# A change to a kernel

A Trainium2 kernel in raw Bass. Each change is traced through the code before it is run; then its result is given, and at the end why.

## The inputs

From the reference program:

~~~python
kernel_name = 'mk_cond_seq_d4_seqx_r4_2608f1'
~~~

The reference program's inputs, by name, type and shape:

~~~text
x: float32 [32, 64, 256]
cond_1024: float32 [32, 256]
mask_BxS_bf0: bool [32, 64]
L0_cond_w_adaln1: float32 [512, 256]
L0_cond_b_adaln1: float32 [512]
L0_cond_w_adaln2: float32 [512, 256]
L0_cond_b_adaln2: float32 [512]
L0_cond_wq: float32 [256, 256]
L0_cond_bq: float32 [256]
L0_cond_wk: float32 [256, 256]
L0_cond_bk: float32 [256]
L0_cond_wv: float32 [256, 256]
L0_cond_bv: float32 [256]
L0_cond_wo: float32 [256, 256]
L0_cond_bo: float32 [256]
L0_cond_w1: float32 [1024, 256]
L0_cond_b1: float32 [1024]
L0_cond_w2: float32 [256, 1024]
L0_cond_b2: float32 [256]
L1_cond_norm1_w: float32 [256]
L1_cond_norm1_b: float32 [256]
L1_cond_norm2_w: float32 [256]
L1_cond_norm2_b: float32 [256]
L1_cond_adaln1_W: float32 [256, 768]
L1_cond_adaln1_b: float32 [768]
L1_cond_adaln2_W: float32 [256, 768]
L1_cond_adaln2_b: float32 [768]
L1_cond_in_proj_W: float32 [256, 1024]
L1_cond_conv_w: float32 [512, 1, 4]
L1_cond_conv_b: float32 [512]
L1_cond_x_proj_W: float32 [512, 80]
L1_cond_dt_proj_W: float32 [16, 512]
L1_cond_dt_proj_b: float32 [512]
L1_cond_A_log: float32 [512, 32]
L1_cond_Dp: float32 [512]
L1_cond_out_proj_W: float32 [512, 256]
L1_cond_w1: float32 [256, 384]
L1_cond_w2: float32 [256, 384]
L1_cond_w3: float32 [384, 256]
L2_cond_Wqkv: float32 [256, 768]
L2_cond_Wproj: float32 [256, 256]
L2_cond_bproj: float32 [256]
L2_cond_W1: float32 [256, 1024]
L2_cond_b1: float32 [1024]
L2_cond_W2: float32 [1024, 256]
L2_cond_b2: float32 [256]
L2_cond_g1: float32 [256]
L2_cond_be1: float32 [256]
L2_cond_g2: float32 [256]
L2_cond_be2: float32 [256]
L2_cond_Wada: float32 [256, 1536]
L2_cond_bada: float32 [1536]
L3_cond_adaln_mamba_w: float32 [256, 768]
L3_cond_adaln_mamba_b: float32 [768]
L3_cond_adaln_mlp_w: float32 [256, 768]
L3_cond_adaln_mlp_b: float32 [768]
L3_cond_mlp_w1: float32 [256, 512]
L3_cond_mlp_w2: float32 [256, 512]
L3_cond_mlp_w3: float32 [512, 256]
L3_cond_fwd_in_w: float32 [256, 1024]
L3_cond_fwd_xproj_w: float32 [512, 640]
L3_cond_fwd_dt_bias: float32 [512]
L3_cond_fwd_A_log: float32 [512, 64]
L3_cond_fwd_D: float32 [512]
L3_cond_fwd_out_w: float32 [512, 256]
L3_cond_bwd_in_w: float32 [256, 1024]
L3_cond_bwd_xproj_w: float32 [512, 640]
L3_cond_bwd_dt_bias: float32 [512]
L3_cond_bwd_A_log: float32 [512, 64]
L3_cond_bwd_D: float32 [512]
L3_cond_bwd_out_w: float32 [512, 256]
~~~

## The kernel

This version passes the check below. Parts that the changes do not touch are left out, as marked.

~~~python
import itertools
from contextlib import ExitStack
import numpy as np
import concourse.bass as bass
from concourse import mybir
P = 128
D = 256
KC = D // P
BATCH, SEQ = 32, 64
TOKENS = BATCH * SEQ
T = 512
NBLK = TOKENS // T
BB = T // SEQ
# ... lines 14 to 19 left out
DC = DI // P
SCALED = 3
EPS = 1e-5
SITES_AHEAD = 6
# ... lines 24 to 38 left out
VCONV = _at
NVEC = _at + 16
SITES = [
# ... lines 42 to 54 left out
SCALE, SHIFT, GATE = range(3)
# ... lines 56 to 61 left out
DIRS = ("fwd_", "bwd_")
# ... lines 63 to 66 left out
DECAYS = {1: 6, 3: 7}
INPUTS = 3
# ... lines 69 to 76 stand in the diff
    return 2 <= r < RUNS and r % 2 == 0
def copier(r, name):
# ... lines 79 to 145 left out
        self.at, t, self.stride = {}, 0, stride
# ... lines 147 to 153 left out
    def read(self, name, later):
        return self.piece(name, self.at[name][1] - 1) + later
# ... lines 156 to 169 left out
def pipe_steps1():
    pe, act, dve, pool = [], [], [], []
    for r in range(-1, RUNS + 1):
# ... lines 173 to 184 left out
        if head and r % 2 == 0:
            a += ["silu_x"]
        if norms:
            a += ["square"] if not (first and gated) else []
            v += ["mean", "normed"]
            g += ["scaled", "skip0", "h", "skip1"] if r % 2 else ["scaled", "h"]
        if head and r % 2 == 0:
            a += ["bc"]
        if r == RUNS:
            a += ["var", "rstd"]
        ups = [f"up{j}" for j in range(HIDDEN1)] if gated else []
        if gated:
            a += ["gate0", "square", "gate1", "gate2"] if first else [f"gate{j}" for j in range(HIDDEN1)] + ["silu_g"]
        if not first:
            v += ups
# ... lines 200 to 208 stand in the diff
            v += [f"dt{j}" for j in range(DC)]
            g += ["product0", "product1"]
# ... lines 211 to 214 left out
        if head:
            a += ["bt", "dtx0", "dtx1"] + (["silu_z"] if 0 <= r and r % 2 == 0 else [])
            v += ["dtx2", "dtx3"]
        for to, names in ((act, a), (dve, v), (pool, g)):
            to += [f"{n}@{r}" for n in names]
    return pe, act, dve, pool
def pipe_steps3():
    pe, act, dve, pool = [], [], [], []
    for r in range(-1, RUNS):
# ... lines 224 to 244 left out
        to = a if copier(r, "in") == "act" else v
# ... lines 246 to 255 left out
        if head:
            to = a if copier(r, "dt") == "act" else v
# ... lines 258 to 264 left out
        for to, names in ((act, a), (dve, v), (pool, g)):
# ... lines 266 to 289 left out
        now, mlp, nxt = 0 <= i < NBLK, i >= 1, i < NBLK
# ... lines 291 to 353 left out
def build(nc, a, out, c_rows):
# ... lines 355 to 358 left out
    with ctx:
# ... lines 360 to 365 left out
        MOD = SPENT[:, 256:].rearrange("p (s k c b) -> p s k c b", s=len(SITES), k=3, c=KC)
        VEC = sb("vectors", [P, NVEC])
# ... lines 368 to 381 left out
        WORK = sb("work", [P, 21504])
        PS = ctx.enter_context(nc.psum_tensor("psum", [P, 8, T], f32))
# ... lines 384 to 397 left out
        S = region(WORK, 14336, PAIRS, HEADS, SEQ)
# ... lines 399 to 413 left out
        Z1, XS1, XC1 = (region(WORK, o, DC, T) for o in (1024, 3072, 5120))
# ... lines 415 to 481 left out
        ADA, at = {}, 0
# ... lines 483 to 489 left out
        def vec(name, c):
            return ZERO[:, 0:1] if name is None else VEC[:, VCOL[name] + c:VCOL[name] + c + 1]
# ... lines 492 to 498 left out
        mods_psum = sem("mods_psum")
        mods_done = sem("mods_done")
# ... lines 501 to 527 left out
        def _(sp):
            def load(dst, src, s):
# ... lines 530 to 675 left out
        def _(pe):
            def pipeline(l):
# ... lines 678 to 680 left out
                def made(engine, name):
                    pe.wait_ge(st[engine].semaphore, st[engine].lead(name))
# ... lines 683 to 744 left out
                def beside1(r):
                    product, turn, by = jobs_of(r)
                    head, ends = r < RUNS - 1, r >= 2 and r % 2 == 0
                    norm1, gated = r % 2 == 1 and head, r >= 3 and r % 2 == 1 or r == RUNS
# ... lines 749 to 776 left out
                    def up():
                        for j in range(HIDDEN1):
                            yield from product(f"up{j}", [by("dve", f"up{j}")], chunk(WM1["w2"], j), h2)
# ... lines 780 to 866 left out
                def held_down(r, product, by):
                    def gelus_made(k):
                        if k == 0:
                            pe.wait_ge(mods_done, len(SITES))
# ... lines 871 to 970 left out
                yield
                if l - 1 in HELD:
# ... lines 973 to 979 stand in the diff
                    for s, j in pl.adds.get(q, ()):
# ... lines 981 to 996 left out
            def attention(l, following, preceding=None):
                st = steps[l]
                mine = st["pe"]
                def made(engine, name):
                    pe.wait_ge(st[engine].semaphore, st[engine].lead(name))
# ... lines 1002 to 1006 left out
                def site_sums(s, bank):
                    site = SITES[s]
                    claim(bank, (mods_copied, s - 1) if s in FIRST_SITES else (mods_done, s + 1))
                    pe.wait_ge(dma_ada[site["w"]], 16)
                    for kind, first in enumerate((site["scale"], site["shift"], site["gate"])):
                        if first is None:
                            continue
                        for c in range(KC):
                            o = (kind * KC + c) * BATCH
                            for k in range(KC):
                                last = nc.tensor.matmul(
                                    PS[:, bank, o:o + BATCH], ADA[site["w"]][:, k, (first + c) * P:(first + c + 1) * P],
                                    (CSILU if site["silu"] else COND)[:, k, :], start=(k == 0), stop=(k == KC - 1))
                    last.then_inc(mods_psum, 1)
# ... lines 1021 to 1023 left out
                for i in range(-1 if l == 0 else 0, NBLK + 1):
# ... lines 1025 to 1027 left out
                    def ahead(second, last):
                        name = second if l == 0 else last
                        while i == NBLK and name and pipe[l + 1]["pe"].next < pipe[l + 1]["pe"].place[f"{name}@-1"]:
                            next(following)
# ... lines 1032 to 1100 left out
                    def up(*chunks):
                        for j in chunks:
                            if j == 0:
                                made("dve", f"ln2_h@{i}")
                            product(f"up{j}", (6, 7, 5)[j % 3], by("act", f"gelu{j}"),
                                    [W1A[:, k, j * P:(j + 1) * P] for k in range(KC)], [H2[:, k, :] for k in range(KC)])
# ... lines 1107 to 1136 left out
                    ahead("in1", "in1")
                    if mlp:
                        if l == 0 and i == 1:
                            pe.wait_ge(dma_mlp0, 16 * 2)
                        if l == 2 and i == 1:
# ... lines 1142 to 1149 stand in the diff
                    if now:
                        for c in range(KC):
                            project("q", c, 0, 2 + c)
                    if l == 0 and i < 0:
                        site_sums(1, 1)
                    ahead("in3", "in3")
                    if mlp:
# ... lines 1157 to 1163 stand in the diff
                        made("act", f"q1@{i}")
                        score(0)
# ... lines 1166 to 1172 left out
                    if now:
                        score(1)
# ... lines 1175 to 1181 stand in the diff
                        score(2)
                        turn(0)
                    others(4)
                    behind("down0")
                    if mlp:
                        up(4)
                    if now:
# ... lines 1189 to 1195 stand in the diff
                    if now:
                        turn(1)
# ... lines 1198 to 1204 stand in the diff
                    if mlp:
                        down(0, 1)
# ... lines 1207 to 1215 left out
                    if now:
                        for c, bank in enumerate((7, 3)):
# ... lines 1218 to 1229 left out
        def _(act):
            f = nc.scalar.activation
            EXP_LN, GELU, SILU, SOFTPLUS = 6, 10, 18, 24
            def tables(which):
                act.add_instruction(mybir.InstLoadActFuncSet(
                    name=nc.get_next_instruction_name(), engine=act.engine, act_func_set_id=which, ins=[], outs=[]))
# ... lines 1236 to 1238 left out
            def pipeline(l):
                pl, st, ss, buf = PIPES[l], pipe[l], scan_sems[l], AHEAD[l]
                mine = st["act"]
                def made(engine, name):
                    act.wait_ge(st[engine].semaphore, st[engine].lead(name))
# ... lines 1244 to 1258 left out
                def deviation(r, plan, rstd, done):
                    yield plan.read("var", 0 if l == 1 and r % 2 else 2)
                    made("pe", f"var@{r}")
                    f(rstd, rstd, ACT.Ln, bias=EPSC[:, 0:1]).then_inc(done("var"), 1)
                    made("act", f"var@{r}")
                    f(rstd, rstd, ACT.Exp, scale=-0.5).then_inc(done("rstd"), 1)
                def gate(r, tensor, at, last, name, done, copied="act"):
                    yield at
                    made(copied, f"{last}@{r}")
                    tables(SILU)
                    f(tensor, tensor, ACT.Silu).then_inc(done(name), 1)
# ... lines 1270 to 1280 stand in the diff
                        made("pe", f"dtx{t}@{r}")
                        f(buf["dtx"][(r + 1) % 2][:, t, :], bank[f"dtx{t}"], ACT.Copy).then_inc(done(f"dtx{t}"), 1)
                def beside1(r):
                    plan, bank, done = jobs_of(r)
                    head, ends = r < RUNS - 1, r >= 2 and r % 2 == 0
                    norm1, gated = r % 2 == 1 and head, r >= 3 and r % 2 == 1 or r == RUNS
# ... lines 1287 to 1298 stand in the diff
                        f(TAP1[:, j % 2, 0, :], bank[f"in{j}"], ACT.Copy).then_inc(done(f"raw{j}"), 1)
                    def taps(j):
                        yield plan.read(f"in{j}", 6)
                        made("dve", f"conv{j}_3@{r}")
                        if j < DC - 1:
                            raw(j)
                        far, near = TAP1[:, j % 2, 0, :], TAP1[:, j % 2, 1, :]
                        made("act", f"raw{j}@{r}")
                        at = VCONV + j * 4
                        f(near, far, ACT.Copy, scale=VEC[:, at + 1:at + 2]).then_inc(done(f"near{j}"), 1)
                        made("act", f"near{j}@{r}")
                        f(far, far, ACT.Copy, scale=VEC[:, at:at + 1]).then_inc(done(f"far{j}"), 1)
                    def low_rank():
                        yield plan.read("bc", 0 if norm1 else 2)
                        made("pe", f"bc@{r}")
                        if r >= 0:
                            act.wait_ge(crow_out[1], 16 * (r + 1))
                        f(XDBL[0:80, :], bank["bc"][0:80, :], ACT.Copy).then_inc(done("bc"), 1)
# ... lines 1317 to 1331 left out
                    if gated:
                        for j in range(HIDDEN1):
                            yield plan.read(f"gate{j}", 0 if norm1 else 2)
                            made("pe", f"gate{j}@{r}")
                            f(SG1(r)[:, j, :], bank[f"gate{j}"], ACT.Copy).then_inc(done(f"gate{j}"), 1)
                            if norm1 and j == 0:
                                yield from square(r, plan, done)
                        if not norm1:
                            yield from gate(r, SG1(r), plan.read("gate2", 4), "gate2", "silu_g", done)
                    if r < RUNS and norms:
                        yield from deviation(r, plan, bank["var"], done)
# ... lines 1343 to 1351 stand in the diff
                        yield from low_rank()
                    if head:
                        yield from softplus(r, plan, done)
                    if head:
                        yield plan.read("bt", -2 if norm1 else 2)
                        made("pe", f"bt@{r}")
                        if r < 0:
                            act.wait_ge(dma_nil, 16)
                        elif r >= 1:
                            act.wait_ge(diagonal_out[1], 16 * r)
                        f(buf["b"][(r + 1) % 2], bank["bt"][:, 0:TT * 80].rearrange(
                            "p (t n) -> p t n", t=TT)[:, :, 16:48], ACT.Copy).then_inc(done("bt"), 1)
# ... lines 1364 to 1366 left out
                def beside3(r):
# ... lines 1368 to 1402 left out
                    if head:
                        made(copier(r, "in"), f"in3@{r}")
                        f(XS3, XS3, ACT.Silu).then_inc(done("silu_x"), 1)
# ... lines 1406 to 1409 left out
                    if head:
                        if copier(r, "dt") == "act":
                            for j in range(DC):
                                yield plan.read(f"dt{j}", 1)
                                made("pe", f"dt{j}@{r}")
                                f(buf["dt"][(r + 1) % 2][:, j, :], bank[f"dt{j}"], ACT.Identity,
                                  bias=vec(f"L3_cond_{DIRS[(r + 1) % 2]}dt_bias", j)).then_inc(done(f"dt{j}"), 1)
# ... lines 1417 to 1421 left out
                        f(BCROW, bank["bc"], ACT.Copy).then_inc(done("bc"), 1)
# ... lines 1423 to 1426 left out
                        f(buf["b"][(r + 1) % 2], bank["bt"][:, 0:TT * 64].rearrange("p (t n) -> p t n", t=TT),
                          ACT.Copy).then_inc(done("bt"), 1)
                        yield from scaled_inputs(r, plan, bank, done)
                beside = beside1 if l == 1 else beside3
                def finish():
                    def done(name):
                        return mine.sem(name)
# ... lines 1434 to 1441 left out
                    for i in range(2):
                        made("pe", f"var_{i}")
                        f(RSTD_L[:, HALF[i]], PS[:, 4 + i, 0:T // 2], ACT.Ln, bias=EPSC[:, 0:1]).then_inc(done(f"var_{i}"), 1)
                        made("act", f"var_{i}")
                        f(RSTD_L[:, HALF[i]], RSTD_L[:, HALF[i]], ACT.Exp, scale=-0.5).then_inc(done(f"rstd_{i}"), 1)
# ... lines 1447 to 1450 left out
                def decay_of(q):
# ... lines 1452 to 1464 left out
                    f(seqs[:, :, lo:lo + SEQ - 1], dts[:, :, lo:lo + SEQ - 1], ACT.Exp,
                      scale=rate).then_inc(ss["decay_ready"], 1)
                def scale_input(s, t):
# ... lines 1468 to 1475 left out
                    weight = buf["b"][r % 2][:, t, n:n + 1]
# ... lines 1477 to 1486 left out
                    elif not loaded:
                        f(buf["diagonal"][:, s // 2 % 2, s % 2, :], IDENT[:, :], ACT.Copy,
                          scale=weight).then_inc(ss["scaled_ready"], 1)
                yield from beside(-1)
                yield
                if l - 1 in HELD:
                    act.wait_ge(steps[l - 1]["pe"].semaphore, steps[l - 1]["pe"].lead(f"up{MLP // P - 1}@{NBLK}"))
                    act.wait_ge(mods_psum, len(SITES))
# ... lines 1495 to 1514 left out
            def attention(l, following, preceding=None):
                cfg, st = ATTN[l], steps[l]
                mine = st["act"]
                tables(EXP_LN)
                for i in range(-1 if l == 0 else 0, NBLK + 1):
                    now, mlp, nxt = 0 <= i < NBLK, i >= 1, i < NBLK
                    def made(engine, name):
                        act.wait_ge(st[engine].semaphore, st[engine].lead(f"{name}@{i}"))
                    def done(name):
                        return mine.sem(f"{name}@{i}")
                    def ahead(second, last):
                        name = second if l == 0 else last
                        while i == NBLK and name and pipe[l + 1]["act"].next < pipe[l + 1]["act"].place[f"{name}@-1"]:
                            next(following)
# ... lines 1529 to 1534 stand in the diff
                            f(dst[:, c, :], PS[:, bank + c, :], ACT.Identity,
                              bias=vec(cfg["b" + name], c)).then_inc(done(f"{name}{c}"), 1)
                    def square(name, centred, to):
                        made("dve", f"{name}_centred")
                        f(to, centred, ACT.Square).then_inc(done(f"{name}_square"), 1)
                    def rsqrt(name, bank, rstd):
                        made("pe", f"{name}_var")
                        f(rstd, PS[:, bank, :], ACT.Ln, bias=EPSC[:, 0:1]).then_inc(done(f"{name}_var"), 1)
                        made("act", f"{name}_var")
                        f(rstd, rstd, ACT.Exp, scale=-0.5).then_inc(done(f"{name}_rstd"), 1)
# ... lines 1545 to 1551 left out
                    def site_copied(s, bank):
                        if l or i:
                            return
                        act.wait_ge(mods_psum, s + 1)
                        for kind, first in ((SHIFT, SITES[s]["shift"]), (GATE, SITES[s]["gate"]), (SCALE, SITES[s]["scale"])):
                            for c in range(KC):
                                o = (kind * KC + c) * BATCH
                                last = f(MOD[:, s, kind, c, :], PS[:, bank, o:o + BATCH], ACT.Identity,
                                         bias=vec(SITES[s]["b"], first + c))
# ... lines 1561 to 1568 left out
                    def outputs(p):
                        made("pe", f"av{p}")
                        for c in range(KC):
# ... lines 1572 to 1591 stand in the diff
                        square("next", NEXT_A[0], NEXT_A[1])
                    behind("rstd")
# ... lines 1594 to 1600 left out
                    if nxt:
                        rsqrt("next", 4, NEXT_A[2])
# ... lines 1603 to 1610 stand in the diff
                        site_copied(2, 5)
                        turned(0)
# ... lines 1613 to 1619 stand in the diff
                        turned(1)
                        exps(3)
# ... lines 1622 to 1628 left out
                    if i == 1:
# ... lines 1630 to 1633 left out
                        f(rates, rates, ACT.Copy, scale=-1.0)
# ... lines 1635 to 1643 left out
        def _(dve):
# ... lines 1645 to 1649 left out
            def pipeline(l):
                pl, st, ss, buf = PIPES[l], pipe[l], scan_sems[l], AHEAD[l]
                mine = st["dve"]
                def made(engine, name):
                    dve.wait_ge(st[engine].semaphore, st[engine].lead(name))
# ... lines 1655 to 1658 left out
                def by_sequence(ap):
                    return ap.rearrange("p (b s) -> p b s", s=SEQ)
                def zero_first(q):
                    col = SEQ - 1 if q // pl.steps % 2 else 0
                    v.memset(by_sequence(buf["decay"][q % DECAYS[l]])[:, :, col:col + 1], 0.0).then_inc(ss["zeroed"], 1)
                def gated(r, plan, bank, done, name, total, c, b, site):
# ... lines 1665 to 1668 left out
                    v.tensor_tensor(product, product, gate, ALU.mult).then_inc(done(name), 1)
                    yield plan.read(name, 4)
                    made("dve", f"{name}@{r}")
                    v.tensor_tensor(x, x, bank[name], ALU.add).then_inc(done(total), 1)
                def tail(r, plan, bank, done, yt, z, z_made, b, between=()):
# ... lines 1674 to 1680 left out
                    for i in range(TT):
# ... lines 1682 to 1687 left out
                        v.tensor_tensor(YG[:, :, tokens], by_chunk(bank[f"ytb{i}"]), z[:, :, tokens],
                                        ALU.mult).then_inc(done(f"ytb{i}"), 1)
# ... lines 1690 to 1697 left out
                def normed(r, plan, bank, done):
# ... lines 1699 to 1701 left out
                    v.tensor_tensor(XC, XC, bank["var"].unsqueeze(1).broadcast_to([P, KC, T]),
                                    ALU.mult).then_inc(done("normed"), 1)
                def rectify(r, plan, bank, done, bias):
                    for j in range(DC):
# ... lines 1706 to 1709 left out
                        v.tensor_scalar(buf["dt"][(r + 1) % 2][:, j, :], bank[f"dt{j}"], vec(bias, j), None,
# ... lines 1711 to 1716 left out
                def convolve(r, plan, bank, done, j):
                    x = by_sequence(bank[f"in{j}"])
                    totals = {"conv": by_sequence(XS1[:, j, :]), "back": by_sequence(XC1[:, j, :])}
# ... lines 1720 to 1728 stand in the diff
                        if (d, shift) == ("conv", 0):
                            v.tensor_scalar(XS1[:, j, :], bank[f"in{j}"], weight, bias, ALU.mult,
                                            ALU.add).then_inc(done(f"conv{j}_0"), 1)
                            continue
                        if (d, shift) == ("back", 0):
                            v.tensor_scalar(totals[d][:, :, SEQ - 1:SEQ], x[:, :, SEQ - 1:SEQ], weight, bias, ALU.mult,
                                            ALU.add).then_inc(done(f"back{j}_0"), 1)
                            continue
                        before = {("back", 1): f"conv{j}_0", ("conv", 1): f"back{j}_1"}
                        made("dve", before.get((d, shift), f"{d}{j}_{shift - 1}") + f"@{r}")
                        inside = slice(0, SEQ - shift) if d == "back" else slice(shift, SEQ)
                        of = x[:, :, shift:SEQ] if d == "back" else x[:, :, 0:SEQ - shift]
# ... lines 1741 to 1746 stand in the diff
                    norm1, mlp = r % 2 == 1 and head, r >= 3 and r % 2 == 1 or r == RUNS
                    norms = ends or r % 2 == 1 and r > 0
                    nb = (r + 1) // 2 % NBLK if r % 2 else r // 2 - 1
                    if r == 0:
                        x = X[:, :, (NBLK - 1) * T:NBLK * T]
                        for c in range(KC):
                            yield plan.read(f"down{c}", 3)
                            made("pe", f"down{c}@{r}")
                            v.scalar_tensor_tensor(out=x[:, c, :], in0=bank[f"down{c}"], scalar=vec(ATTN[0]["b2"], c),
                                                   in1=x[:, c, :], op0=ALU.add, op1=ALU.add).then_inc(done(f"end{c}"), 1)
                    if ends:
                        yield from tail(r, plan, bank, done, YT1(r), Z1, f"silu_z@{r - 2}", nb)
# ... lines 1759 to 1765 stand in the diff
                        for j in range(HIDDEN1):
                            yield plan.read(f"up{j}", 3)
                            made("pe", f"up{j}@{r}")
                            made("act", f"silu_g@{r}")
                            v.tensor_tensor(GLU1(r)[:, j, :], SG1(r)[:, j, :], bank[f"up{j}"],
                                            ALU.mult).then_inc(done(f"up{j}"), 1)
# ... lines 1772 to 1785 left out
                def beside3(r):
# ... lines 1787 to 1810 left out
                    if closes(r):
                        for j in range(DC):
# ... lines 1813 to 1815 left out
                            v.tensor_tensor(GLU3[:, j, :], SG3[:, j, :], bank[f"up{j}"],
                                            ALU.mult).then_inc(done(f"up{j}"), 1)
# ... lines 1818 to 1825 left out
                def finish():
                    b = NBLK - 1
                    def done(name):
                        return mine.sem(name)
# ... lines 1830 to 1833 left out
                    def residual(name, total, i, bank, site):
# ... lines 1835 to 1838 left out
                        v.tensor_tensor(product, product, gate, ALU.mult).then_inc(done(f"{name}_{i}"), 1)
                        made("dve", f"{name}_{i}")
                        x = X[:, :, b * T + i * T // 2:b * T + (i + 1) * T // 2]
                        v.tensor_tensor(x, x, halved(PS[:, bank, :]), ALU.add).then_inc(done(f"{total}_{i}"), 1)
# ... lines 1843 to 1860 left out
                    for i in range(2):
                        made("act", f"rstd_{i}")
                        made("pool", f"scaled_{i}")
                        v.tensor_tensor(XC_L[:, :, HALF[i]], XC_L[:, :, HALF[i]],
                                        RSTD_L[:, HALF[i]].unsqueeze(1).broadcast_to([P, KC, T // 2]),
                                        ALU.mult).then_inc(done(f"normed_{i}"), 1)
                    for i in range(2):
                        made("pe", f"up_{i}")
                        made("act", f"silu_g_{i}")
                        v.tensor_tensor(GLU_L[:, :, HALF[i]], SG_L[:, :, HALF[i]], bank_pair(2 + 2 * i),
                                        ALU.mult).then_inc(done(f"up_{i}"), 1)
                    for i in range(2):
                        residual("down", "end", i, 6 + i, 7)
                yield from beside(-1)
                for q in range(DECAYS[l]):
                    zero_first(q)
                yield
                for q in range(pl.scans):
                    s, j = divmod(q, DC)
# ... lines 1880 to 1887 left out
                    v.tensor_tensor_scan(buf["ring"][s % RING][:, along, j], buf["decay"][q % DECAYS[l]][:, along],
                                         PS[:, 4 + q % LOOKAHEAD, along], 0.0, ALU.mult,
# ... lines 1890 to 1905 left out
            def attention(l, following, preceding=None):
# ... lines 1907 to 1915 left out
                def site_made(s, bank):
                    s_, b_ = SITES[s], PS[:, bank, :]
                    if s in FIRST_SITES:
                        dve.wait_ge(mods_copied, s - 1)
                    else:
                        dve.wait_ge(mods_psum, s + 1)
                    for kind, first in () if s in FIRST_SITES else ((SHIFT, s_["shift"]), (GATE, s_["gate"]), (SCALE, s_["scale"])):
                        if first is None:
                            continue
                        c = VCOL[s_["b"]] + first
                        v.tensor_tensor(MOD[:, s, kind, :, :],
                                        b_[:, kind * KC * BATCH:(kind + 1) * KC * BATCH].rearrange(
                                            "p (c n) -> p c n", c=KC),
                                        VEC[:, c:c + KC].unsqueeze(2).broadcast_to([P, KC, BATCH]), ALU.add)
                    dve.drain()
                    v.tensor_scalar(MOD[:, s, SCALE, :, :], MOD[:, s, SCALE, :, :], 1.0, None,
                                    ALU.add).then_inc(mods_done, 1)
                    dve.drain()
                    if s_["norm"]:
                        wcol, bcol = (VEC[:, VCOL[n]:VCOL[n] + KC].unsqueeze(2).broadcast_to([P, KC, BATCH])
                                      for n in s_["norm"])
                        product = TMP_A[:, 0:KC * BATCH].rearrange("p (c n) -> p c n", c=KC)
                        v.tensor_tensor(product, MOD[:, s, SCALE, :, :], bcol, ALU.mult)
                        dve.drain()
                        v.tensor_tensor(MOD[:, s, SHIFT, :, :], MOD[:, s, SHIFT, :, :], product, ALU.add)
                        v.tensor_tensor(MOD[:, s, SCALE, :, :], MOD[:, s, SCALE, :, :], wcol, ALU.mult)
                        dve.drain()
# ... lines 1943 to 1945 left out
                for i in range(-1 if l == 0 else 0, NBLK + 1):
                    now, mlp, nxt = 0 <= i < NBLK, i >= 1, i < NBLK
                    upcoming = 2 * l if i + 1 < NBLK else 2 * l + 2
                    def made(engine, name, at=i):
                        dve.wait_ge(st[engine].semaphore, st[engine].lead(f"{name}@{at}"))
                    def done(name):
                        return mine.sem(f"{name}@{i}")
                    def ahead(second, last):
                        name = second if l == 0 else last
                        while i == NBLK and name and pipe[l + 1]["dve"].next < pipe[l + 1]["dve"].place[f"{name}@-1"]:
                            next(following)
# ... lines 1957 to 1959 left out
                    def residual(total, source, at, c, bank, bias, gate):
                        x = X[:, c, (i - 1) * T:i * T]
                        made("pe", f"{source}{c}", at)
                        if gate is None:
                            v.scalar_tensor_tensor(out=x, in0=PS[:, bank, :], scalar=bias, in1=x,
                                                   op0=ALU.add, op1=ALU.add).then_inc(done(f"{total}{c}"), 1)
                            return
                        by_sequence = MOD[:, gate, GATE, c, (i - 1) * BB:i * BB].unsqueeze(2).broadcast_to([P, BB, SEQ])
                        v.scalar_tensor_tensor(out=seqs(PS[:, bank, :]), in0=seqs(PS[:, bank, :]), scalar=bias,
                                               in1=by_sequence, op0=ALU.add,
                                               op1=ALU.mult).then_inc(done(f"{total}{c}_gated"), 1)
                        made("dve", f"{total}{c}_gated")
                        v.tensor_tensor(x, x, PS[:, bank, :], ALU.add).then_inc(done(f"{total}{c}"), 1)
# ... lines 1973 to 1976 left out
                    def add_chunks(name, of, to):
                        v.tensor_tensor(to[:, 0, :], of[:, 0], of[:, 1], ALU.add).then_inc(done(name), 1)
                    def normed(name, h, rstd):
                        made("act", f"{name}_rstd")
                        made("dve", f"{name}_scaled")
                        v.tensor_tensor(h, h, rstd.unsqueeze(1).broadcast_to([P, KC, T]),
                                        ALU.mult).then_inc(done(f"{name}_normed"), 1)
# ... lines 1984 to 1987 left out
                    def seen(p):
# ... lines 1989 to 1991 left out
                        v.scalar_tensor_tensor(
                            out=s, in0=PS[:, 0:2, :].rearrange("p c (h m) -> p (c h) m", m=SEQ),
                            scalar=float(HD) ** -0.5, in1=add.unsqueeze(1).broadcast_to([P, HEADS, SEQ]),
                            op0=ALU.mult, op1=ALU.add).then_inc(done(f"seen{p}"), 1)
# ... lines 1996 to 2002 left out
                    def normalise(p):
                        made("act", f"exp{p}")
                        v.reduce_sum(inverse[:, p, :], S[:, p, :, :], AX.X).then_inc(done(f"total{p}"), 1)
                        made("dve", f"total{p}")
                        v.reciprocal(inverse[:, p, :], inverse[:, p, :]).then_inc(done(f"inverse{p}"), 1)
                    def others(s):
                        site_made(s, (7, 6, 5)[s % 3])
                    behind("mean")
                    if mlp:
                        for c, bank in enumerate((7, 3)):
# ... lines 2013 to 2019 stand in the diff
                        n = (i + 1) % NBLK
# ... lines 2021 to 2037 stand in the diff
                    if mlp:
                        normed("ln2", H2, LN_A[2])
                    if now:
                        if i == 0:
                            if l == 0:
                                dve.wait_ge(dma_mask, 16 * 2)
                                v.tensor_scalar(KEYADD[:, :, :], KEYU8[:, :, :], -3e38, 10.0, ALU.mult, ALU.mult)
                                dve.drain()
                            else:
                                dve.wait_ge(vbd_zeroed, 2)
                        seen(0)
# ... lines 2049 to 2057 stand in the diff
                        seen(1)
                        normalise(0)
                    if nxt:
                        v.tensor_tensor(both(NEXT_A[0]), both(NEXT_A[0]), wide(upcoming, SCALE, (i + 1) % NBLK),
                                        ALU.mult).then_inc(done("next_scaled"), 1)
# ... lines 2063 to 2109 left out
        def _(pool):
# ... lines 2111 to 2118 left out
            def pipeline(l):
                pl, st, ss, buf = PIPES[l], pipe[l], scan_sems[l], AHEAD[l]
                mine = st["pool"]
                def made(engine, name):
                    pool.wait_ge(st[engine].semaphore, st[engine].lead(name))
                def sequences(ap):
                    return ap.rearrange("p c (b s) -> p c b s", s=SEQ)
                def by_sequence(ap):
                    return ap.rearrange("p (b s) -> p b s", s=SEQ)
                def wide(site, kind, b):
                    return MOD[:, site, kind, :, b * BB:(b + 1) * BB].unsqueeze(3).broadcast_to([P, KC, BB, SEQ])
                def skip(r, done, halves=(0, 1), first=4):
                    at = VCOL["L1_cond_Dp" if l == 1 else f"L3_cond_{DIRS[r % 2]}D"]
                    for i in halves:
# ... lines 2133 to 2137 left out
                        to = skip_at(l, r)[:, 2 * i:2 * i + 2, :].rearrange("p j t -> p (j t)")
                        g.tensor_tensor(by_chunk(to), buf["xs"][:, :, HALF[i]],
                                        VEC[:, at:at + DC].unsqueeze(2).broadcast_to([P, DC, T // 2]),
                                        ALU.mult).then_inc(done(f"skip{i}"), 1)
                def add_halves(name, of, done):
                    g.tensor_tensor(SQ[:, 0, :], of[:, 0, :], of[:, 1, :], ALU.add).then_inc(done(name), 1)
                def norm(r, plan, done, site, to, nb, free, later=None, between=()):
# ... lines 2145 to 2153 left out
                    g.tensor_tensor(sequences(XC), sequences(XC), wide(site, SCALE, nb),
                                    ALU.mult).then_inc(done("scaled"), 1)
# ... lines 2156 to 2163 left out
                def multiply(r, i, done):
                    made("act", f"softplus@{r}")
                    g.tensor_tensor(buf["soft"](r)[:, :, HALF[i]], buf["dt"][(r + 1) % 2][:, :, HALF[i]],
                                    buf["xs"][:, :, HALF[i]], ALU.mult).then_inc(done(f"product{i}"), 1)
                def beside1(r):
                    plan, head, ends = pl.plans[r], r < RUNS - 1, r >= 2 and r % 2 == 0
                    norm1 = r % 2 == 1 and 0 < r
                    nb = (r + 1) // 2 % NBLK if r % 2 else r // 2 - 1
                    def done(name):
                        return mine.sem(f"{name}@{r}")
# ... lines 2174 to 2181 left out
                    if r % 2 and head and r >= 0:
                        for j in range(DC):
                            for shift, scaled in ((2, "near"), (3, "far")):
# ... lines 2185 to 2189 left out
                                to = by_sequence(XC1[:, j, :])[:, :, 0:SEQ - shift]
                                of = by_sequence(TAP1[:, j % 2, 3 - shift, :])[:, :, shift:SEQ]
# ... lines 2192 to 2199 left out
                    def done(name):
                        return mine.sem(f"{name}@{r}")
# ... lines 2202 to 2275 left out
                    def made(engine, name):
                        pool.wait_ge(st[engine].semaphore, st[engine].lead(f"{name}@{i}"))
# ... lines 2278 to 2350 left out
~~~

## The check

Each version is built for the chip and then run in the instruction-level simulator with its race detector on. The run must end, and the outputs must be finite and agree with the reference within bounds. A version can fail by a data race, a semaphore race, a deadlock, NaN or inf, wrong values, a read of memory that it has not written, or a refusal by the build. The simulator fills memory that was never written with NaN and refuses most reads of bytes that still belong to an earlier tile.

## Change 1, to the kernel above

~~~diff
--- before.py
+++ after.py
@@ -69,8 +69,7 @@
 MADE_HERE = 2
 PREPARE = 10
 HELD = (0,)
-CONVOLVE = {True: [("conv", 0), ("back", 0), ("back", 1), ("conv", 1), ("conv", 2), ("back", 2), ("conv", 3), ("back", 3)],
-            False: [("conv", 0), ("back", 0), ("back", 1), ("conv", 1), ("conv", 2), ("conv", 3)]}
+CONVOLVE = [("conv", 0), ("back", 0), ("back", 1), ("conv", 1), ("conv", 2), ("conv", 3)]
 def normalises(r):
     return r % 2 == 1 and 0 < r < RUNS - 1 or closes(r)
 def closes(r):
@@ -200,9 +199,11 @@
         if r < RUNS and norms:
             a += ["var", "rstd"]
         if first:
-            v += [f"{d}{j}_{i}" for j in range(DC) for d, i in CONVOLVE[r < 0]] + ups
+            v += [f"{d}{j}_{i}" for j in range(DC) for d, i in CONVOLVE] + ups if r >= 0 else [
+                f"{d}{j}_{i}" for d in ("conv", "back") for j in range(DC) for i in range(1, 4)]
             g += [f"back{j}_{i}" for j in range(DC) for i in (2, 3)] if r >= 0 else []
             taps = [f"{n}{j}" for j in range(DC) for n in ("raw", "near", "far")] if r >= 0 else []
+            a += [] if r >= 0 else [f"{n}{j}" for j in range(DC) for n in ("base", "mirror")]
             a += (["silu_g"] if gated else []) + taps[:9] + ["silu_x"] + taps[9:] + ["bc"]
         if head:
             a += ["softplus"]
@@ -973,7 +974,7 @@
                     pe.wait_ge(steps[l - 1]["act"].semaphore, steps[l - 1]["act"].lead(f"gelu{MLP // P - 1}@{NBLK}"))
                 else:
                     pe.wait_ge(steps[l - 1]["dve"].semaphore, steps[l - 1]["dve"].lead(f"end1@{NBLK}"))
-                pe.wait_ge(mods_done, len(SITES))
+                pe.wait_ge(mods_done, SITES_AHEAD + 1)
                 for q in range(-LOOKAHEAD, max(pl.adds) + 1):
                     if q + LOOKAHEAD < pl.scans:
                         scan_input(q + LOOKAHEAD)
@@ -1142,8 +1143,6 @@
                             pe.wait_ge(pipe[1]["dve"].semaphore, END1)
                         made("dve", f"ln2_added@{i}")
                         average("ln2_mean", 5, by("dve", "ln2_centred"), LN_A[1])
-                    if l == 0 and i == NBLK:
-                        site_sums(6, 4)
                     if nxt:
                         made("dve", f"next_added@{i}")
                         average("next_mean", 4, by("dve", "next_centred"), NEXT_A[1])
@@ -1157,7 +1156,7 @@
                         made("dve", f"ln2_squares@{i}")
                         average("ln2_var", 7, by("act", "ln2_var"), LN_A[1])
                     if l == 0 and i == NBLK:
-                        site_sums(7, 4)
+                        site_sums(6, 4)
                     behind("var")
                     if now:
                         values(0, 4)
@@ -1175,7 +1174,12 @@
                     others(2)
                     behind("up2")
                     ahead(None, "bc")
-                    if mlp:
+                    if l == 0 and i == NBLK:
+                        up(0, 1, 2)
+                        ahead("bc", None)
+                        up(3)
+                        ahead("dt3", None)
+                    elif mlp:
                         up(0, 1, 2, 3)
                     others(3)
                     if now:
@@ -1189,7 +1193,9 @@
                         attend(0)
                     if mlp:
                         up(5, 6, 7)
-                    ahead(None, "dtx3")
+                    ahead("dtx3", "dtx3")
+                    if l == 0 and i == NBLK:
+                        site_sums(7, 7)
                     if now:
                         score(3)
                     others(5)
@@ -1198,7 +1204,6 @@
                     behind("down1")
                     if mlp:
                         down(0, 0)
-                    ahead("bt", None)
                     if now:
                         attend(1)
                         turn(2)
@@ -1270,11 +1275,15 @@
                     tables(EXP_LN)
                 def softplus(r, plan, done):
                     yield plan.read("dt3", 5)
+                    if l == 1 and r < 0:
+                        tables(SOFTPLUS)
                     made("dve" if l == 1 else copier(r, "dt"), f"dt3@{r}")
                     dt = buf["dt"][(r + 1) % 2]
-                    tables(SOFTPLUS)
+                    if l == 3 or r >= 0:
+                        tables(SOFTPLUS)
                     f(dt, dt, ACT.Softplus).then_inc(done("softplus"), 1)
-                    tables(EXP_LN)
+                    if l == 3 or r >= 0:
+                        tables(EXP_LN)
                 def scaled_inputs(r, plan, bank, done):
                     for t in (0, 1):
                         yield plan.read(f"dtx{t}", 0 if l == 1 and r % 2 else 2)
@@ -1287,12 +1296,23 @@
                     norms = ends or r % 2 == 1 and r > 0
                     def silu_x(at, source, ready, inside=None):
                         yield at
+                        if r < 0:
+                            tables(SILU)
                         ready()
-                        tables(SILU)
+                        if r >= 0:
+                            tables(SILU)
                         f(XS1, source, ACT.Silu).then_inc(done("silu_x"), 1)
                         if inside:
                             inside()
-                        tables(EXP_LN)
+                        if r >= 0:
+                            tables(EXP_LN)
+                    def bases(j):
+                        at = VCONV + j * 4 + 3
+                        for name, to in (("base", XS1), ("mirror", XC1)):
+                            yield plan.read(f"in{j}", 2)
+                            made("pe", f"in{j}@{r}")
+                            f(to[:, j, :], bank[f"in{j}"], ACT.Identity, bias=vec("L1_cond_conv_b", j),
+                              scale=VEC[:, at:at + 1]).then_inc(done(f"{name}{j}"), 1)
                     def raw(j):
                         if j >= 2:
                             made("pool", f"back{j - 2}_3@{r}")
@@ -1343,9 +1363,8 @@
                     if norm1:
                         if gated:
                             yield from gate(r, SG1(r), plan.read("var", 4), "gate2", "silu_g", done)
-                        if r >= 0:
-                            for j in range(DC - 1):
-                                yield from taps(j)
+                        for j in range(DC if r < 0 else DC - 1):
+                            yield from bases(j) if r < 0 else taps(j)
                         yield from silu_x(plan.read("in3", 7), XS1, convolved, (lambda: raw(DC - 1)) if r >= 0 else None)
                         if r >= 0:
                             yield from taps(DC - 1)
@@ -1529,6 +1548,7 @@
                     def behind(name):
                         while l == 2 and i == 0 and pipe[1]["act"].next < pipe[1]["act"].place[f"{name}@{RUNS}"]:
                             next(preceding)
+                    second_lead = l == 0 and i == NBLK
                     def project(name, dst, bank):
                         for c in range(KC):
                             made("pe", f"{name}{c}")
@@ -1572,20 +1592,23 @@
                             last = f(AO[:, c, p * P:(p + 1) * P], PS[:, 4, c * P:(c + 1) * P],
                                      ACT.Identity, bias=vec(cfg["bv"], c))
                         last.then_inc(done(f"o{p}"), 1)
-                    def gelus(*chunks):
-                        tables(GELU)
+                    def gelus(*chunks, load=True, unload=True):
+                        if load:
+                            tables(GELU)
                         for j in chunks:
                             made("pe", f"up{j}")
                             f(gelu_of(l, i, j), PS[:, (6, 7, 5)[j % 3], :], ACT.Gelu,
                               bias=vec(cfg["b1"], j)).then_inc(done(f"gelu{j}"), 1)
-                        tables(EXP_LN)
+                        if unload:
+                            tables(EXP_LN)
                     behind("yt")
                     if now:
                         project("k", KF, 0)
                     behind("square")
+                    ahead("mirror1", None)
                     if mlp:
                         square("ln2", LN_A[0], LN_A[1])
-                    ahead(None, "silu_x")
+                    ahead("mirror3", "silu_x")
                     if now:
                         project("q", Q, 2)
                     if nxt:
@@ -1603,8 +1626,13 @@
                     if now:
                         exps(0)
                     behind("silu_g")
-                    ahead(None, "bc")
-                    if mlp:
+                    ahead("silu_x", "bc")
+                    if mlp and second_lead:
+                        gelus(0, 1, 2, unload=False)
+                        ahead("bc", None)
+                        gelus(3, load=False, unload=False)
+                        ahead("softplus", None)
+                    elif mlp:
                         gelus(0, 1, 2, 3)
                     if now:
                         exps(1)
@@ -1613,7 +1641,6 @@
                         site_copied(3, 7)
                     if mlp:
                         gelus(4, 5, 6, 7)
-                    ahead("silu_x", None)
                     if now:
                         exps(2)
                         outputs(0)
@@ -1720,9 +1747,8 @@
                     bias = vec("L1_cond_conv_b", j)
                     yield plan.read(f"in{j}", 3)
                     made("pe", f"in{j}@{r}")
-                    if r >= 0:
-                        made("pool", f"skip1@{r}")
-                    for i, (d, shift) in enumerate(CONVOLVE[r < 0]):
+                    made("pool", f"skip1@{r}")
+                    for i, (d, shift) in enumerate(CONVOLVE):
                         weight = VEC[:, VCONV + j * 4 + 3 - shift:VCONV + j * 4 + 4 - shift]
                         if i > 1:
                             yield plan.read(f"in{j}", 3 + i // 2)
@@ -1741,6 +1767,20 @@
                         plus = totals["conv" if shift == 1 else d][:, :, inside]
                         v.scalar_tensor_tensor(out=totals[d][:, :, inside], in0=of, scalar=weight, in1=plus,
                                                op0=ALU.mult, op1=ALU.add).then_inc(done(f"{d}{j}_{shift}"), 1)
+                def convolve_first(r, plan, bank, done, d, j):
+                    x = by_sequence(bank[f"in{j}"])
+                    total = by_sequence((XS1 if d == "conv" else XC1)[:, j, :])
+                    for shift in range(1, 4):
+                        yield plan.read(f"in{j}", 3)
+                        if shift == 1:
+                            made("act", f"{'base' if d == 'conv' else 'mirror'}{j}@{r}")
+                        else:
+                            made("dve", f"{d}{j}_{shift - 1}@{r}")
+                        weight = VEC[:, VCONV + j * 4 + 3 - shift:VCONV + j * 4 + 4 - shift]
+                        to = total[:, :, 0:SEQ - shift] if d == "back" else total[:, :, shift:SEQ]
+                        of = x[:, :, shift:SEQ] if d == "back" else x[:, :, 0:SEQ - shift]
+                        v.scalar_tensor_tensor(out=to, in0=of, scalar=weight, in1=to, op0=ALU.mult,
+                                               op1=ALU.add).then_inc(done(f"{d}{j}_{shift}"), 1)
                 def beside1(r):
                     plan, bank, done = jobs_of(r)
                     head, ends = r < RUNS - 1, r >= 2 and r % 2 == 0
@@ -1759,7 +1799,11 @@
                     if norms:
                         yield from centre(r, plan, bank, done, nb)
                         yield from normed(r, plan, bank, done)
-                    if norm1:
+                    if norm1 and r < 0:
+                        for d in ("conv", "back"):
+                            for j in range(DC):
+                                yield from convolve_first(r, plan, bank, done, d, j)
+                    elif norm1:
                         for j in range(DC):
                             yield from convolve(r, plan, bank, done, j)
                     if mlp:
@@ -2013,7 +2057,7 @@
                             residual("x", "proj", i - 1, c, bank, vec(cfg["bo"], c), site(0))
                         made("dve", "x1")
                         add_chunks("ln2_added", X[:, :, (i - 1) * T:i * T], LN_A[1])
-                        ahead("back0_3", "in1")
+                        ahead("conv0_3", "in1")
                     if nxt:
                         if l == 0 and i + 1 < NBLK:
                             dve.wait_ge(dma_x[i + 1], 16)
@@ -2021,17 +2065,16 @@
                         add_chunks("next_added", X[:, :, n * T:(n + 1) * T], NEXT_A[1])
                     if mlp:
                         centre("ln2", LN_A[0], 5, i - 1)
-                        ahead("conv1_1", "in3")
+                        ahead("conv1_3", "in3")
                     if nxt:
                         centre("next", NEXT_A[0], 4, (i + 1) % NBLK)
                     behind("normed")
                     if mlp:
-                        if l == 0 and i == NBLK:
-                            site_made(6, 4)
                         made("act", "ln2_square")
                         add_chunks("ln2_squares", LN_A[1], LN_A[1])
                         v.tensor_tensor(both(H2), both(LN_A[0]), wide(2 * l + 1, SCALE, i - 1),
                                         ALU.mult).then_inc(done("ln2_scaled"), 1)
+                        ahead("conv2_2", None)
                     if nxt:
                         made("act", "next_square")
                         add_chunks("next_squares", NEXT_A[1], NEXT_A[1])
@@ -2049,9 +2092,12 @@
                     if mlp:
                         v.tensor_tensor(both(H2), both(H2), wide(2 * l + 1, SHIFT, i - 1),
                                         ALU.add).then_inc(done("ln2_h"), 1)
+                    ahead("conv3_3", None)
                     if l == 0 and i == NBLK:
-                        site_made(7, 4)
-                    ahead("dt3", "dtx3")
+                        site_made(6, 4)
+                    ahead("dtx3", "dtx3")
+                    if l == 0 and i == NBLK:
+                        site_made(7, 7)
                     if now:
                         rest(0)
                     if i == 0:
~~~

### Trace

1. The hunks, in order.
   - `CONVOLVE` becomes one list of six.
   - The run -1 step lists gain ACT `base{j}`, `mirror{j}`; on DVE they lose `conv{j}_0` and `back{j}_0` and now run all `conv{j}_1..3`, then all `back{j}_1..3`.
   - The PE pipeline entry wait on `mods_done` drops from `len(SITES)` to `SITES_AHEAD + 1` = 7.
   - `site_sums(6, 4)` moves to the variance place. `site_sums` for site 7 moves from bank 4 to bank 7, after `up(5, 6, 7)`.
   - PE `up(0..3)` is split around `ahead` calls.
   - `softplus` and `silu_x` move their table loads for run -1.
   - `bases(j)` is new: ACT reads PSUM bank `in{j}` and writes XS1 and XC1.
   - `gelus` gains `load` and `unload`.
   - `convolve_first` is new on DVE. It reads bank `in{j}` and updates XS1 or XC1 in place.
   - DVE `ahead` stops and the `site_made` calls for sites 6 and 7 move.

2. Step lists. For r = -1, ACT emits base0, mirror0, base1, mirror1, up to mirror3, then silu_x and bc, which is the order of the comprehension. DVE emits conv0_1, conv0_2, conv0_3, conv1_1, up to conv3_3, then back0_1 to back3_3; the list comprehension runs d, then j, then i in 1..3. The expression `[...] + ups if r >= 0 else [...]` parses as `([...] + ups) if ...`. Losing `ups` at r = -1 is harmless, since `gated` needs r >= 3 or r == RUNS. The names agree.

3. Arithmetic. `base` writes w[3]·x + bias over all of XS1 for chunk j, because `at = VCONV + j * 4 + 3`. `mirror` writes the same to XC1. Shift 1 uses column 2, shift 2 column 1 and shift 3 column 0. For conv, `total[:, :, shift:SEQ]` takes x[0:SEQ-shift]; for back, the destination and source ranges are exchanged. The old list gave the same taps, with the tap-0 value taken from XS1 for back. Does any DVE update precede its seed? Shift 1 waits for `base{j}` or `mirror{j}`, and later shifts wait for their predecessor. The values are right.

4. Operands. Identity with a [P,1] bias and a [P,1] scale is an allowed ACT form, reading PSUM and writing SBUF. `scalar_tensor_tensor` has one PSUM input and one SBUF input, within the one-PSUM-input limit.

5. Tables. At i == NBLK, `now` and `nxt` are false in layer 0. `silu_x@-1` loads SILU and does not restore; `gelus(0, 1, 2, unload=False)` loads GELU; `bc` is a Copy; `gelus(3, load=False, ...)` stays on GELU. Softplus loads SOFTPLUS, and `gelus(4, 5, 6, 7)` loads GELU and restores EXP_LN. The printed order gives each function its set. The position of the ln2 Ln and Exp pair is left out.

6. Could the new order deadlock? PE issues up0..2, bc, up3, through dt3, up4..7, through dtx3, then site 7. ACT issues gelu0..2, bc, gelu3, softplus, gelu4..7. Every wait points to earlier work in the printed order. All conv chunks now precede any back chunk, so the four `in` banks must be held together. The bank plan is left out and no cycle can be shown from it.

7. Site 7 in bank 7. `up7` uses `(6, 7, 5)[7 % 3]` = bank 7, read by gelu7; `claim` stands before the sums, with its body left out. DVE `site_made(7, 7)` waits for `mods_psum` 8, reads bank 7, then raises `mods_done` to 8. The pipeline entry on PE now accepts 7. That covers bank 4, site 6. Scan inputs go to `PS[:, 4 + q % LOOKAHEAD]`; with LOOKAHEAD 4, q = 3 would write bank 7 behind a wait that does not cover site 7's reader. LOOKAHEAD and the body of `scan_input` are left out, and `held_down` keeps its own wait for 8. This remains an open risk.

8. The banks `in{j}` under the two new readers. ACT queues these one after another:
   `f(to[:, j, :], bank[f"in{j}"], ACT.Identity, ...)` with done `base{j}`, then the same read with done `mirror{j}`.
   DVE `convolve_first` for conv waits only `made("act", f"{'base' if d == 'conv' else 'mirror'}{j}@{r}")`, so `base{j}`, and then reads `bank[f"in{j}"]` three times. Is `mirror{j}` ordered with `conv{j}_1`? The only wait of `mirror{j}` in `bases` is on PE `in{j}`. `conv{j}_1` waits for nothing after `base{j}`. At j = 0 nothing orders the two.

9. First trip, j = 0. When base0 completes, DVE may start conv0_1 on 512 fp32 columns of bank in0, while ACT starts mirror0 on the same 512 columns and 128 partitions. The bytes written differ (XS1 by DVE, XC1 by ACT), so SBUF is clean. PSUM is not: the Trainium skill's PSUM page states that ScalarE and VectorE on one bank and quadrant at once raise a collision, reads against reads included, and that colliding reads return wrong data. A middle trip, j = 1, has the same shape if DVE reaches conv1_1 while mirror1 runs. At j = 3, DVE reaches conv3 late, after `ahead("conv3_3", None)`, probably past mirror3.

10. Does another printed line separate them? The unchanged `taps(j)` makes ACT wait for `conv{j}_3` on DVE before `raw(j)` reads the same bank, and `raw(DC - 1)` runs only after `convolved`. So for r >= 0 the two readers are kept apart by a wait; `bases` has no such wait on `mirror`. The back updates do wait for `mirror{j}`, so only conv against mirror is exposed.

11. Weighing. Step 8's unordered use of bank in0 by ACT and DVE is on every schedule, because base0's completion releases conv0_1 and nothing orders it against mirror0, which follows base0 in ACT's queue. Step 7's narrowed wait could add a true write-against-read race on bank 7, depending on lines left out. Lists, tables and arithmetic hold. What could spare the version is a detector that ignores reads against reads, together with a scan depth that avoids bank 7. The forecast is a PSUM bank conflict or data race as the first failure, with real doubt.

Verdict before the run: it fails with a data race (chance of passing: 42 in 100).

### Result

The version failed with a data race.

~~~text
PsumBankConflict: PSUM bank conflict (core 0): DVE READ(psum) and the earlier Activation READ(psum) both use PSUM bank 0, partitions 0-31, and nothing orders them: the earlier instruction is Activation instruction #173 and engine DVE is only synchronized with Activation instructions through #172.
Prior Instruction I-37007 : ACT Activation wait:S[pe_pipe1]>=1 out=[dt.float32@work_set+5120:[[21504, 128], [1, 512]]] in=[dt.float32@psum_set:[[4096, 128], [1, 512]], dt.float32@vectors_set+46:[[134, 128], [1, 1]], dt.float32@vectors_set+121:[[134, 128], [1, 1]], 0] func=ActivationFunctionType.Identity  update:S[act_pipe1]++1
Current Instruction I-47744 : DVE TensorScalarPtr wait:S[act_pipe1]>=1 out=[dt.float32@work_set+3073:[[21504, 128], [64, 8], [1, 63]]] in=[dt.float32@psum_set:[[4096, 128], [64, 8], [1, 63]], dt.float32@vectors_set+120:[[134, 128], [1, 1]], dt.float32@work_set+3073:[[21504, 128], [64, 8], [1, 63]]] op0=AluOpType.mult reverse0=False op1=AluOpType.add reverse1=False apply_transpose=False is_tensor_scalar_addr=False is_scalar_tensor_tensor=True is_tensor_tensor_scan=False negate_second_output=False  update:S[dve_pipe1]++1
~~~

## Trying a fix

Steps 8 and 9 found it: Activation #173 is `mirror0`, writing `work_set+5120` (XC1) from bank 0. DVE `conv0_1` holds only `S[act_pipe1]>=1`, which `base0` raises. The conv branch must wait for `mirror{j}`, whose later place on ACT covers `base{j}` too.

~~~diff
--- before.py
+++ after.py
@@ -1774,5 +1774,5 @@
                         yield plan.read(f"in{j}", 3)
                         if shift == 1:
-                            made("act", f"{'base' if d == 'conv' else 'mirror'}{j}@{r}")
+                            made("act", f"mirror{j}@{r}")
                         else:
                             made("dve", f"{d}{j}_{shift - 1}@{r}")
~~~

Both ACT reads of bank `in{j}` now finish before the first DVE read, for all four chunks. No count changes. `mirror{j}` waits only for PE `in{j}`, as `base{j}` does, and the printed stops place no DVE result needed by it after the conv step, so a deadlock is unlikely. The remaining risk is step 7: if the left-out LOOKAHEAD reaches bank 7, the entry wait for 7 leaves the site 7 reader unordered. The choice of bank 7 suggests that scans avoid it. Chance of passing: 70 in 100.

The patched version failed with a data race.

~~~text
RaceCondition: Single-core race (core 0)
WRITE(weights_c) without proper synchronization with prior op READ(weights_c) which is PE instruction #935, but this WRITE is only synchronized with PE instructions through #930.
Prior Instruction I-3018 :  PE Matmult out=[dt.float32@psum_set+3648:[[4096, 128], [1, 32]]] in=[dt.float32@cond_set:[[64, 128], [1, 32]], dt.float32@weights_c_set+12800:[[15360, 128], [1, 128]]] start_tensor_calc=True stop_tensor_calc=False tile_size=(128, 128) tile_position=(0, 0) 
Current Instruction I-47822 : DVE Memset out=[dt.float32@weights_c_set+12352:[[15360, 128], [64, 8]]] mode=Const constant=0  update:S[zeroed1]++1
~~~

### A second try, on top of the first

The `mirror0` conflict is gone and a fault it hid now shows. PE #935 writes `psum_set+3648`, bank 7 column 64, so it is a shift matmul of `site_sums(7, 7)`, reading its weights at `weights_c_set+12800`. The DVE memset from `zero_first` starts at 12352 with 8 steps of 64, ending at 12800. DVE knew PE only through #930. The wait for `mods_psum` 8 stands in `site_made(7, 7)`, which the change put after `ahead("dtx3", "dtx3")`. The `next` that issues `dtx3` likely runs on through the `zero_first` loop to the following bare `yield`. The memsets must follow that wait; moving the `yield` in front of them does this without disturbing the work PE needs before site 7. Step 7's open bank 7 order is closed too, by a wait at input 3.

~~~diff
--- before.py
+++ after.py
@@ -978,4 +978,6 @@
                 for q in range(-LOOKAHEAD, max(pl.adds) + 1):
                     if q + LOOKAHEAD < pl.scans:
+                        if q + LOOKAHEAD == 3:
+                            pe.wait_ge(mods_done, len(SITES))
                         scan_input(q + LOOKAHEAD)
                     for s, j in pl.adds.get(q, ()):
@@ -1917,7 +1919,7 @@
                         residual("down", "end", i, 6 + i, 7)
                 yield from beside(-1)
+                yield
                 for q in range(DECAYS[l]):
                     zero_first(q)
-                yield
                 for q in range(pl.scans):
                     s, j = divmod(q, DC)
~~~

The memsets now stand after `site_made(7, 7)`, whose wait for 8 covers every site 7 matmul. The number of yields and of `zeroed` increments is unchanged, and the attention code printed waits for no `zeroed`. The PE wait for `mods_done` 8 needs only site 7's sums, issued earlier, so it should not deadlock. Another early write over the site 7 weights, or a left-out bank order, could still fail. Chance of passing: 72 in 100.

The patched version passed the check.

The run confirms that both reported faults are gone, in the simulator and not on a chip. The patch cures them. No run tested the `mods_done` guard alone; it rests on the left-out `LOOKAHEAD` and may add more order than needed, giving up part of the earlier scan inputs the change allowed. That one `next` runs from `dtx3` through the memsets is also a guess, which the pass fits. Moving the `yield` gives up the memsets' early issue. The try's word that the PE wait for `mods_done` 8 needs only site 7's sums is too short: DVE raises that count in `site_made(7, 7)`, behind its run -1 steps through `dtx3`, so the wait needs those steps too.

## Why change 1 failed

The rule for the first fault is in the Trainium skill's PSUM page: two engines on one bank and quadrant collide, ScalarE read with VectorE read included, raising an error and mostly giving wrong data. The kernel before the change read the `in{j}` products at run -1 from DVE alone in the printed code. On trn2 the two reads would raise that error if they overlapped in time; no chip run of this version is shown.

The second fault is a write over bytes that another engine may still be reading. A write into reused SBUF must be ordered after the last read by another engine. Before the change, `site_made(7, 4)` stood in front of `ahead("dt3", "dtx3")`, which in layer 0 goes only as far as `dt3`, so its wait on PE's last site came before the memsets behind `dtx3`. The change put `ahead("dtx3", "dtx3")` in front of that wait.

The trace in hindsight. The forecast was right. Steps 8 and 9 decided it.

One number is false. Step 9 has conv0_1 on "512 fp32 columns"; the slice `0:SEQ - shift` over 8 sequences gives 8 × 63 = 504. Of the two, only `mirror0` reads 512.

Step 7 rested on left-out lines and a guessed LOOKAHEAD of 4; the second message is about SBUF weights, not bank 7, and the patched version puts a wait where bank 7 might be reached. The trace followed the move of `site_made(7, 7)` for its bank and its count but did not ask what DVE issues in the `ahead` call now in front of it; the second fault lay there.

Step 9's word on j = 3 was a guess about timing, and its "after" is wrong: `ahead("conv3_3", None)` is the call that issues the conv3 updates. Step 11's doubt about a detector that ignores reads against reads is settled by the first message. Step 6's bank plan stays unprinted, but the patched version keeps its order of the run -1 work and ends.

To carry over. When a change lets two engines access one PSUM bank in the same quadrant, check that every access by one is ordered before or after every access by the other, not just the one that produced an operand, because reads against reads collide too. Either engine may be the one that waits. When a change moves a wait behind other work, check whether that work overwrites what the wait protected.
